# A change to a kernel

A Trainium2 kernel in raw Bass. Each change is traced through the code before it is run; then its result is given, and at the end why.

## The inputs

From the reference program:

~~~python
kernel_name = 'mk_xattn_ffn_d1_seqx_r2_272f84'
~~~

The reference program's inputs, by name, type and shape:

~~~text
x: float32 [2, 1024, 2048]
ctx_4096: float32 [2, 2048, 2048]
L0_xattn_x1_scale: float32 [1]
L0_xattn_x1_zp: float32 [1]
L0_xattn_x2_scale: float32 [1]
L0_xattn_x2_zp: float32 [1]
L0_ffn_W_base: float32 [2048, 2048]
L0_ffn_b_base: float32 [2048]
L0_ffn_W_router: float32 [8, 2048]
L0_ffn_lora_A: float32 [8, 16, 2048]
L0_ffn_lora_B: float32 [8, 2048, 16]
~~~

## The kernel

This version passes the check below. Parts that the changes do not touch are left out, as marked.

~~~python
import concourse.bass as bass
from concourse import mybir
from contextlib import ExitStack
FP32 = mybir.dt.float32
FP16 = mybir.dt.float16
I32 = mybir.dt.int32
U8 = mybir.dt.uint8
ALU = mybir.AluOpType
ACT = mybir.ActivationFunctionType
AX = mybir.AxisListType
P = 128
BATCH = 2
TOKENS = 1024
D = 2048
KT = D // P
JT = D // P
CH = 512
NC = TOKENS // CH
W3 = 342
NCH = 3
QW = NCH * W3
WIDTH = [W3, W3, TOKENS - 2 * W3]
NEED = [3, 6, 8]
RING = 4
NQ = 3
TT = TOKENS // P
E, R = 8, 16
AR = E * R + E
# ... lines 29 to 33 left out
HALF = KT // 2
PAIRS = KT // 2
STEPS = BATCH * JT
GROUPS = [[0, 1, 2]] + [[n] for n in range(3, JT)] + [[JT, JT + 1]] + [[n] for n in range(JT + 2, STEPS)]
ORDER = [(n, c) for c in range(NCH) for n in range(3)]
# ... lines 39 to 52 stand in the diff
PRODUCTS = 7
HOLES = 4
W_SLOTS = 10
PLAIN = NC * JT
DIFF_AT = [2, 3, 4, 6, 7, 8, 10, 11]
# ... lines 58 to 60 left out
MADE_AT = {p: k for k, (p, _, _) in enumerate(MADE)}
# ... lines 62 to 65 left out
def xattn_ffn(nc, x, xT, ctx, s1, z1, s2, z2, w_t, w_n, bias, ar, b_t, outT):
    es = ExitStack()
    with es:
# ... lines 69 to 76 left out
        def small(name, shape, dtype=FP32):
# ... lines 78 to 80 left out
            return place(name, shape, dtype, take(name, n * (2 if dtype == FP16 else 4)))
        XB = [take(f"xb{b}", JT * 2 * TOKENS * 2) for b in range(BATCH)]
        Q = take("q", KT * QW * 2)
# ... lines 84 to 86 left out
        ACC = take("acc", TOKENS * 4)
        XT = take("xt", 3 * TOKENS * 4)
        x2p = [place(f"x2p{b}", [P, JT, 2, TOKENS], FP16, XB[b]) for b in range(BATCH)]
        q1T = [place("q1T0", [P, KT, QW], FP16, XB[1]), place("q1T1", [P, KT, QW], FP16, Q)]
        ROW_AT = [XB[0], XB[1] + KT * QW * 2]
        ROW_SLOTS = [7, 2]
        rows = [[place(f"rows{b}_{s}", [P, D], FP32, ROW_AT[b] + s * D * 4) for s in range(ROW_SLOTS[b])] for b in range(BATCH)]
        q1u = [[place(f"q1u{b}_{s}", [P, D], U8, ROW_AT[b] + ROW_SLOTS[b] * D * 4 + s * D) for s in range(2)] for b in range(BATCH)]
        q1w = [[place(f"q1w{b}_{s}", [P, D // 2], FP16, ROW_AT[b] + ROW_SLOTS[b] * D * 4 + s * D) for s in range(2)] for b in range(BATCH)]
        ar_f = place("ar_f", [P, KT, AR], FP32, ROW_AT[1] + 2 * D * 4 + 2 * D)
        ctx_f = [place(f"ctx_f{s}", [P, KT * P], FP32, C + s * KT * P * 4) for s in range(2)]
        ctx_u = [place("ctx_u0", [P, KT * P], U8, CU), place("ctx_u1", [P, KT * P], U8, XB[1] + JT * 2 * TOKENS * 2 - KT * P)]
        ctx_q = [place(f"ctx_q{s}", [P, KT, P], FP16, CR + s * KT * P * 2) for s in range(NQ)]
        xt = [place(f"xt{s}", [P, TOKENS], FP32, XT + s * TOKENS * 4) for s in range(3)]
        acc = place("acc", [P, TOKENS], FP32, ACC)
        ar_p = [small(f"ar_p{s}", [P, KT, AR1], FP16) for s in range(2)]
        w_p = [[place(f"w_p{s}_{h}", [P, KT, P], FP16, Q + (2 * s + h) * KT * P * 2) for h in range(2)] for s in range(2)]
# ... lines 104 to 109 left out
        natT = place("natT", [3 * TT, BATCH, P], FP32, C + 4 * CH * 4)
        logit = place("logit", [P, TT, E], FP32, C + 4 * CH * 4 + BATCH * P * 4)
        rank = place("rank", [P, TT, E], FP32, C + 4 * CH * 4 + BATCH * P * 4 + TT * E * 4)
        ex = place("ex", [P, TT, E], FP32, C + 4 * CH * 4 + BATCH * P * 4 + 2 * TT * E * 4)
        xd = [place(f"xd{s}", [P, TOKENS], FP32, C + s * TOKENS * 4) for s in range(2)]
        xd_p = [place(f"xd_p{s}", [P, 2, TOKENS], FP16, C + (2 + s) * TOKENS * 4) for s in range(2)]
        w_q = [place(f"w_q{s}", [P, 2, CH], FP32, C + s * 2 * CH * 4) for s in range(4)]
        rstdB = place("rstdB", [P, TOKENS], FP32, CR)
        meanB = place("meanB", [P, TOKENS], FP32, CR + TOKENS * 4)
        shiftB = place("shiftB", [P, TOKENS], FP32, CR + 2 * TOKENS * 4)
        HW_AT = [CU, XT]
        hwT = [[place(f"hwT{b}_{h}", [P, TOKENS], FP16, HW_AT[b] + h * TOKENS * 2) for h in range(2)] for b in range(BATCH)]
        TAIL = CU + 2 * TOKENS * 2
        b_f = [place(f"b_f{s}", [P, P], FP32, TAIL + s * P * 4) for s in range(2)]
        b_p = [[place(f"b_p{s}_{h}", [P, P], FP16, TAIL + 2 * P * 4 + (2 * s + h) * P * 2) for h in range(2)] for s in range(2)]
# ... lines 125 to 128 left out
        w_slot = [place(f"w_slot{s}", [P, 2, 2, CH], FP16, SLOT_AT[s]) for s in range(W_SLOTS - HOLES)]
# ... lines 130 to 133 left out
        ident16 = small("ident16", [P, P], FP16)
        identF = small("identF", [P, P])
        ones16 = small("ones16", [P, P], FP16)
# ... lines 137 to 139 left out
        mean1 = small("mean1", [P, BATCH * TT])
        std1 = small("std1", [P, BATCH * TT])
        lnt = [small(f"lnt{s}", [P, 8, 2]) for s in range(2)]
        par = small("par", [P, 25])
        asum = small("asum", [P, AR])
        nat = small("nat", [P, 2, BATCH * TT])
        nv = small("nv", [P, BATCH, 8, TT])
# ... lines 147 to 164 left out
        hsc = small("hsc", [P, BATCH, 2])
# ... lines 166 to 168 left out
        S1, Z1, S2, Z2 = pc(0), pc(1), pc(2), pc(3)
        IS1, IS2, C1, C2, D1, D2 = pc(4), pc(5), pc(6), pc(7), pc(8), pc(9)
        RC1, RC2, LO1, HI1, LO2, HI2 = pc(10), pc(11), pc(12), pc(13), pc(14), pc(15)
        S12, ND1S, ND2S, DDS, YB = pc(16), pc(17), pc(18), pc(19), pc(20)
        T0, T1, T2, NIS1 = pc(21), pc(22), pc(23), pc(24)
# ... lines 174 to 176 left out
        pair = [es.enter_context(nc.psum_tensor(f"pair{i}", [P, 2 * CH], FP32)) for i in range(4)]
        bank = [pair[i // 2][:, (i % 2) * CH:(i % 2 + 1) * CH] for i in range(8)]
        scratch = nc.dram_tensor("scratch", [8, P], FP32, kind="Internal").ap()
        x_kept = nc.dram_tensor("x_kept", [JT, P, TOKENS], FP32, kind="Internal").ap()
        xd_kept = nc.dram_tensor("xd_kept", [JT, P, 2, TOKENS], FP16, kind="Internal").ap()
        nat_rows = nc.dram_tensor("nat_rows", [BATCH, 3, TOKENS], FP32, kind="Internal").ap()
        def sem(name):
            return es.enter_context(nc.semaphore(name))
# ... lines 185 to 188 left out
        par_step = sem("par_step")
        half_landed = sem("half_landed")
        const_ready = sem("const_ready")
        ones_set = sem("ones_set")
        rows_landed = [[sem(f"rows_landed{b}_{s}") for s in range(ROW_SLOTS[b])] for b in range(BATCH)]
        ln_stat = sem("ln_stat")
        ln_newton = sem("ln_newton")
        ln_var = sem("ln_var")
# ... lines 197 to 202 stand in the diff
        bound_wide = sem("bound_wide")
        bound_turned = sem("bound_turned")
        xscale_ready = sem("xscale_ready")
        ctx_landed = [sem(f"ctx_landed{s}") for s in range(2)]
        ctx_bytes = sem("ctx_bytes")
# ... lines 208 to 247 left out
        spread_landed = [sem(f"spread_landed{b}") for b in range(BATCH + 1)]
# ... lines 249 to 287 left out
        last_ready = [sem(f"last_ready{h}") for h in range(2)]
        p1_copied = sem("p1_copied")
        c_taken = sem("c_taken")
        MEAN, VE, STD, RS, RSX, MR, SH, NSM = range(8)
# ... lines 292 to 297 stand in the diff
            return bank[(6, 0)[c] if b == 0 else (2, 3)[c]]
        def base_bank(m):
            return bank[(5, 7, 6, 0)[m % 4]]
        def bound_bank(i):
            return bank[(4, 6, 6)[i]][:, 0:P]
        def h_bound_bank(b):
            return bank[(1, 0)[b]][:, 3 * P:4 * P]
        def w_row(j, s):
            return w_r[s if j >= 2 else 0]
        def lora_bank(m):
            return bank[(1, 4)[m % 2]] if m < PLAIN else bank[(1, 4, 0)[(m - PLAIN) % 3]]
        PRODUCT_BANK = [2, 3, 5, 7, 6]
        def product_bank(i, p):
            return bank[PRODUCT_BANK[(PRODUCTS * i + p) % 5]]
        def w_of(i, p, part):
            s = (PRODUCTS * i + p) % W_SLOTS
            if s < HOLES:
                return x2p[1][:, 2 * s:2 * s + 2, part, CH:TOKENS]
            return w_slot[s - HOLES][:, part, :, :]
        first, second = slice(0, CH), slice(CH, TOKENS)
# ... lines 318 to 332 left out
        LAST = [slice(h * CH // 2, (h + 1) * CH // 2) for h in range(2)]
        LAST_BANK = [2, 3]
        def kept(n):
            return len([m for m in range(JT, n + 1) if m % 3 == n % 3])
        def wait_ctx(engine, n):
            if n in ON_ACT:
# ... lines 339 to 344 stand in the diff
            def load_rows(T):
# ... lines 346 to 352 stand in the diff
                    return
                sp.dma_start(rows[b][s][:, :], x[T, :, :]).then_inc(rows_landed[b][s], 16)
            def load_ctx(n):
                if n >= 2:
                    sp.wait_ge(ctx_bytes, n - 1)
                sp.dma_start(ctx_f[n % 2][:, :], ctx[n // JT, n % JT, :, :, :].rearrange("p k n -> p (k n)")).then_inc(ctx_landed[n % 2], 16)
            def load_xt(n):
# ... lines 360 to 365 left out
                sp.dma_start(xt[n % 3][:, :], xT[j * P:(j + 1) * P, b * TOKENS:(b + 1) * TOKENS]).then_inc(xt_landed[n % 3], 16)
            load_rows(0)
            load_rows(1)
            load_rows(2)
            load_ctx(0)
            load_rows(3)
            load_rows(4)
            load_ctx(1)
            load_rows(5)
            load_rows(6)
            load_ctx(2)
            load_rows(7)
# ... lines 378 to 380 left out
            load_xt(2)
            load_rows(TT)
            load_rows(TT + 1)
            sp.dma_start(bias_s[:, :], bias).then_inc(par_landed, 16)
# ... lines 385 to 391 stand in the diff
                    load_ctx(n + 3)
                if n in LOAD_AT:
                    load_rows(LOAD_AT[n])
                if n == JT - 1:
                    sp.dma_start(ar_f[:, :, :], ar).then_inc(ar_landed, 16)
            def load_wr(j, s):
                if j >= 2:
                    if j == 2:
                        sp.wait_ge(h_ready, BATCH * TT)
                    sp.wait_ge(w_summed, 2 * j)
                elif 2 * j + s:
# ... lines 403 to 416 left out
            def rows_in(b, c):
# ... lines 418 to 420 left out
                t = slice(c * CH, (c + 1) * CH) if b else slice(0, TOKENS)
                for m, dst in enumerate((rstdB, meanB, shiftB)):
                    sp.dma_start(dst[:, t], nat_rows[b, m:m + 1, t].to_broadcast([P, t.stop - t.start])).then_inc(spread_landed[b + c], 16)
# ... lines 424 to 427 left out
            def store(m):
                b, j, c = out_at(m)
                sp.wait_ge(u_ready, m + 1)
                sp.dma_start(outT[j * P:(j + 1) * P, b * TOKENS + c * CH:b * TOKENS + (c + 1) * CH], u[m % 4][:, :]).then_inc(stored[m % 4], 16)
# ... lines 432 to 453 left out
            def load_wq(i, s):
                if i == 0:
                    sp.wait_ge(xd_stored, 32 * UNITS)
                elif s == 0:
                    sp.wait_ge(s_lo, PRODUCTS * (i - 1) + 5)
                elif s == 1:
                    sp.wait_ge(s_lo, PRODUCTS * (i - 1) + 6)
                elif s == 2:
# ... lines 462 to 479 left out
            sp.wait_ge(stat_ready, BATCH)
# ... lines 481 to 485 left out
            for n in range(STEPS - 3, STEPS):
                sp.wait_ge(x_stored[n % 3], 16 * kept(n))
            sp.wait_ge(lo_done, STEPS)
            sp.wait_ge(acc_done, STEPS)
# ... lines 490 to 502 left out
            for j in range(1, JT):
                if j in DIFF_AT:
                    load_xd(DIFF_AT.index(j))
# ... lines 506 to 524 left out
                if j in DIFF_AT:
                    store_xd(DIFF_AT.index(j))
# ... lines 527 to 555 left out
            for h in range(2):
                sp.wait_ge(last_ready[h], 1)
                t0 = b * TOKENS + c * CH
# ... lines 559 to 562 left out
        def _(act):
# ... lines 564 to 568 left out
            def ln_std_of(g):
                t0, w = LN_GROUPS[g]
                act.wait_ge(ln_var, g + 1)
                A.activation(std1[:, t0:t0 + w], lnt[g % 2][:, 0, 0:w], ACT.Sqrt).then_inc(ln_std, 1)
            def ln_bytes_of(T):
                b = T // TT
                g, m = LN_OF[T]
                act.wait_ge(ln_scale, g + 1)
                if T % TT >= 2:
                    act.wait_ge(q1_turned, T - 1)
                A.activation(q1u[b][T % 2][:, :].rearrange("p (m k e) -> p m e k", e=2, k=P),
                             rows[b][T % ROW_SLOTS[b]][:, :].rearrange("p (m e k) -> p m e k", e=2, k=P), ACT.Identity,
                             bias=lnt[g % 2][:, 5, m:m + 1], scale=lnt[g % 2][:, 4, m:m + 1]).then_inc(q1_bytes, 1)
            def ln_copy(T):
# ... lines 583 to 589 stand in the diff
                if n >= NQ:
                    act.wait_ge(y_ready, POS[n - NQ, NCH - 1] + 1)
                A.activation(ctx_q[n % NQ][:, :, :].rearrange("p k n -> p (k n)"), ctx_u[n % 2][:, :], ACT.Identity, bias=LO2).then_inc(ctx_ready_act, 1)
            def col_add_of(n):
                act.wait_ge(col_ready, n + 1)
# ... lines 595 to 606 left out
                    act.wait_ge(acc_done, n)
                A.activation(pair[2][:, :], xt[n % 3][:, :], ACT.Square).then_inc(sq_done, 1)
            ln_std_of(0)
            ln_bytes_of(0)
            act.wait_ge(par_step, 4)
# ... lines 612 to 647 stand in the diff
                    ln_copy(BYTES_AT[n - 1])
                if n == JT + 7:
                    act.wait_ge(ar_scaled, 1)
                    A.activation(ar_p[0][:, :, 0:AR], ar_f[:, :, :], ACT.Copy, scale=asc[:, 0:1]).then_inc(ar_hi, 1)
            def w_sums(j):
# ... lines 653 to 687 left out
            def s_high(i, k):
# ... lines 689 to 691 left out
                if k in SUMS:
                    act.wait_ge(wq_sum, 4 * i + SUMS.index(k) + 1)
# ... lines 694 to 697 left out
                elif g == HOLES:
                    act.wait_ge(w_summed, 2 * JT)
                elif g >= HOLES:
                    act.wait_ge(w_lo, 2 * JT)
                    act.wait_ge(g_ready, (0, 0, 0, PLAIN - 1, PLAIN - 1, PLAIN)[g - HOLES])
                else:
                    act.wait_ge(h_ready, BATCH * TT)
# ... lines 705 to 712 left out
            for b in range(BATCH):
# ... lines 714 to 723 left out
            for n in range(STEPS - 3, STEPS):
# ... lines 725 to 727 left out
            for j in range(1, JT):
# ... lines 729 to 734 left out
                if j in DIFF_AT:
                    xd_high(DIFF_AT.index(j))
# ... lines 737 to 759 left out
        def _(dve):
            V = nc.vector
            def ln_stats_of(T):
                b, s = T // TT, T % 2
                g, m = LN_OF[T]
                t0, w = LN_GROUPS[g]
                row = rows[b][T % ROW_SLOTS[b]]
                if T:
                    dve.wait_ge(rows_landed[b][T % ROW_SLOTS[b]], 16 * ((T % TT) // ROW_SLOTS[b] + 1))
                    for q in range(4):
                        ins = V.bn_stats(stats[s][:, q, :], row[:, q * 512:(q + 1) * 512])
                    ins.then_inc(ln_stat, 1)
                dve.wait_ge(ln_stat, 2 * T + 1)
                V.bn_aggr(mv[g % 2][:, m, :], stats[s][:, :, :].rearrange("p a m -> p (a m)")).then_inc(ln_stat, 1)
# ... lines 774 to 780 stand in the diff
            def ln_scale_of(g):
                t0, w = LN_GROUPS[g]
                n = lnt[g % 2]
                dve.wait_ge(ln_std, g + 1)
                V.reciprocal(n[:, 1, 0:w], std1[:, t0:t0 + w]).then_inc(ln_newton, 1)
                dve.wait_ge(ln_newton, 4 * g + 1)
                V.scalar_tensor_tensor(n[:, 2, 0:w], n[:, 1, 0:w], -0.5, n[:, 1, 0:w], ALU.mult, ALU.mult).then_inc(ln_newton, 1)
                dve.wait_ge(ln_newton, 4 * g + 2)
                V.tensor_tensor(n[:, 2, 0:w], n[:, 2, 0:w], n[:, 0, 0:w], ALU.mult).then_inc(ln_newton, 1)
                dve.wait_ge(ln_newton, 4 * g + 3)
                V.scalar_tensor_tensor(n[:, 3, 0:w], n[:, 2, 0:w], 1.5, n[:, 1, 0:w], ALU.add, ALU.mult).then_inc(ln_newton, 1)
                dve.wait_ge(ln_newton, 4 * g + 4)
                V.tensor_scalar(n[:, 4, 0:w], n[:, 3, 0:w], IS1, None, ALU.mult)
                V.scalar_tensor_tensor(n[:, 6, 0:w], n[:, 3, 0:w], NIS1, mv[g % 2][:, 0:w, 0], ALU.mult, ALU.mult).then_inc(ln_shift, 1)
                dve.wait_ge(ln_shift, g + 1)
                V.tensor_scalar(n[:, 5, 0:w], n[:, 6, 0:w], Z1, None, ALU.add).then_inc(ln_scale, 1)
            def bound(b):
# ... lines 798 to 801 left out
                V.scalar_tensor_tensor(bnd[:, :], std1[:, b * TT:(b + 1) * TT], SQRT_D, bnd[:, :], ALU.mult, ALU.add).then_inc(bound_step, 1)
# ... lines 803 to 805 left out
                V.tensor_scalar(red[:, 1:2], red[:, 0:1], YB, 1e-30, ALU.add, ALU.max).then_inc(bound_step, 1)
# ... lines 807 to 818 left out
            def ctx_ready_of(n):
                dve.wait_ge(ctx_bytes, n + 1)
                if n >= NQ:
                    dve.wait_ge(y_ready, POS[n - NQ, NCH - 1] + 1)
                V.tensor_scalar(ctx_q[n % NQ][:, :, :].rearrange("p k n -> p (k n)"), ctx_u[n % 2][:, :], LO2, None, ALU.add).then_inc(ctx_ready_dve, 1)
            def take_y(n, c):
                at = POS[n, c]
                dve.wait_ge(y_ready, at + 1)
                if c == 0:
                    dve.wait_ge(xt_landed[n % 3], 16 * (n // 3 + 1))
                else:
                    dve.wait_ge(y_taken, POS[n, c - 1] + 1)
                if c == NCH - 1:
                    if n >= 2:
                        dve.wait_ge(col_added, n - 1)
                    V.tensor_scalar(colt[:, n % 2:n % 2 + 1], bank[at % RING][:, WIDTH[c]:WIDTH[c] + 1], ND1S, None, ALU.mult).then_inc(col_ready, 1)
                t = slice(c * W3, c * W3 + WIDTH[c])
                V.scalar_tensor_tensor(xt[n % 3][:, t], bank[at % RING][:, 0:WIDTH[c]], S12, xt[n % 3][:, t], ALU.mult, ALU.add).then_inc(y_taken, 1)
# ... lines 837 to 841 left out
            def acc_of(n):
# ... lines 843 to 848 left out
                else:
                    dve.wait_ge(acc_done, n)
                    V.tensor_tensor(acc[:, :], acc[:, :], pair[2][:, :], ALU.add).then_inc(acc_done, 1)
            V.memset(onesF[:, :], 1.0)
            V.memset(ones16[:, :], 1.0).then_inc(ones_set, 1)
            dve.wait_ge(half_landed, 16)
            for q in range(2):
                V.bn_stats(stats[0][:, q, :], rows[0][0][:, q * 512:(q + 1) * 512])
# ... lines 857 to 860 left out
            for q in range(2, 4):
                ins = V.bn_stats(stats[0][:, q, :], rows[0][0][:, q * 512:(q + 1) * 512])
            ins.then_inc(ln_stat, 1)
            dve.wait_ge(par_turned, 1)
            V.tensor_copy(par[:, 0:4], bank[0][:, 0:4]).then_inc(par_copied, 1)
            dve.wait_ge(par_copied, 1)
            V.reciprocal(IS1, S1)
            V.reciprocal(IS2, S2)
            V.tensor_scalar(C1, Z1, ROUND, ROUND, ALU.add, ALU.subtract)
            V.tensor_scalar(C2, Z2, ROUND, ROUND, ALU.add, ALU.subtract).then_inc(par_step, 1)
            ln_stats_of(0)
            dve.wait_ge(par_step, 1)
            V.tensor_scalar(NIS1, IS1, -1.0, None, ALU.mult)
            V.tensor_scalar(C1, C1, 0.0, 255.0, ALU.max, ALU.min)
# ... lines 875 to 894 stand in the diff
            V.tensor_scalar(T1, T1, 255.0, None, ALU.add)
            V.tensor_tensor(T2, D1, D2, ALU.mult).then_inc(par_step, 1)
            dve.wait_ge(par_step, 6)
            V.tensor_scalar(ND1S, ND1S, -1.0, None, ALU.mult)
            V.tensor_scalar(ND2S, ND2S, -1.0, None, ALU.mult)
            V.scalar_tensor_tensor(T0, T0, 255.0, T1, ALU.add, ALU.mult)
            V.tensor_scalar(DDS, T2, S12, float(D), ALU.mult, ALU.mult).then_inc(par_step, 1)
            dve.wait_ge(par_step, 7)
            V.tensor_scalar(T0, T0, S12, float(D), ALU.mult, ALU.mult).then_inc(par_step, 1)
# ... lines 904 to 923 stand in the diff
                V.memset(ar_p[1][:, :, AR:AR1], 0.0)
                dve.wait_ge(ar_landed, 16)
                V.tensor_reduce(red[:, 0:1], ar_f[:, :, :], AX.XY, ALU.max, apply_absolute_value=True).then_inc(ar_max, 1)
                dve.wait_ge(ar_max, 1)
# ... lines 928 to 939 left out
                V.tensor_scalar(asc[:, 0:1], red[:, 3:4], 2.0 ** 14, None, ALU.mult).then_inc(ar_scaled, 1)
            def ar_low():
                dve.wait_ge(ar_hi, 1)
                V.scalar_tensor_tensor(ar_p[1][:, :, 0:AR], ar_f[:, :, :], asc[:, 0:1],
# ... lines 944 to 961 stand in the diff
                if n == JT + 1:
# ... lines 963 to 975 stand in the diff
                if n == JT:
                    take_y(n + 1, 0)
                else:
                    take_y(n, 1)
                acc_of(n - 1)
                if n == JT:
                    take_y(n, 1)
                else:
                    take_y(n, 2)
                if n in STATS_AT:
                    ln_stats_of(STATS_AT[n])
# ... lines 987 to 994 left out
            lo_of(STEPS - 1)
            acc_of(STEPS - 1)
            def w_bound_of(j):
# ... lines 998 to 1002 left out
                V.tensor_scalar(wsum[:, j:j + 1], w[:, 0, 1:2], w[:, 1, 1:2], -1.0, ALU.add, ALU.mult)
                V.tensor_scalar(w_max[:, 0:1], w[:, 0, 0:1], w[:, 1, 0:1], 1e-30, ALU.add, ALU.max)
# ... lines 1005 to 1033 left out
            dve.wait_ge(stat_ready, BATCH)
            V.tensor_copy(asum[:, :], bank[7][:, 64:64 + AR])
            V.tensor_copy(nat[:, :, :].rearrange("p a g -> p (a g)"), bank[7][:, 0:2 * BATCH * TT]).then_inc(nat_prev, 1)
# ... lines 1037 to 1039 left out
            def natural(b):
                g = slice(b * TT, (b + 1) * TT)
                v = 4 * b - 1
                dve.wait_ge(h_ready, (b + 1) * TT)
                for q, n in enumerate(H_BANKS[b]):
                    t0, t1 = 3 * q, min(3 * q + 3, TT)
                    V.tensor_scalar(nv[:, b, MEAN, t0:t1],
                                    bank[n][:, 0:(t1 - t0) * AR1].rearrange("p (t r) -> p t r", r=AR1)[:, :, AR],
                                    xs[:, b, 1:2], 1.0 / D, ALU.mult, ALU.mult)
                V.tensor_scalar(nv[:, b, VE, :], nat[:, 1, g], 1.0 / D, EPS, ALU.mult, ALU.add).then_inc(nat_step, 1)
# ... lines 1050 to 1061 left out
                V.tensor_scalar(nv[:, b, MR, :], nv[:, b, MR, :], -0.5, 1.5, ALU.mult, ALU.add).then_inc(route_step, 1)
# ... lines 1063 to 1067 left out
                V.tensor_scalar(nv[:, b, SH, :], nat[:, 0, g], ND2S, DDS, ALU.mult, ALU.add)
# ... lines 1069 to 1072 left out
            def route(b):
# ... lines 1074 to 1106 left out
                V.tensor_reduce(tile1[:, 0, :], ex[:, :, :], AX.X, ALU.add).then_inc(route_step, 1)
# ... lines 1108 to 1114 left out
                for t in range(TT):
                    ins = V.tensor_tensor(cent[:, t, :, :], cent[:, t, :, :], ex[:, t, :].unsqueeze(2).to_broadcast([P, E, R]), ALU.mult)
                ins.then_inc(hw_ready, 1)
# ... lines 1118 to 1164 left out
            def out_base(m):
# ... lines 1166 to 1170 left out
                if b == 0:
# ... lines 1172 to 1174 left out
                    V.scalar_tensor_tensor(o[:, :], meanB[:, t], wsum[:, j:j + 1], shiftB[:, t], ALU.mult, ALU.add).then_inc(u_step, 1)
                    dve.wait_ge(u_step, v + 1)
                    V.scalar_tensor_tensor(o[:, :], x2p[0][:, j, 1, t], xs[:, 0, 1:2], o[:, :], ALU.mult, ALU.add).then_inc(u_step, 1)
                    dve.wait_ge(u_step, v + 2)
                    V.scalar_tensor_tensor(o[:, :], x2p[0][:, j, 0, t], xs[:, 0, 1:2], o[:, :], ALU.mult, ALU.add).then_inc(u_step, 1)
                else:
                    dve.wait_ge(xr_landed[m % 4], 16 * ((m - PLAIN) // 4 + 1))
                    v = 3 * PLAIN + 2 * (m - PLAIN)
                    V.scalar_tensor_tensor(o[:, :], meanB[:, t], wsum[:, j:j + 1], o[:, :], ALU.mult, ALU.add).then_inc(u_step, 1)
                    dve.wait_ge(u_step, v + 1)
                    V.tensor_tensor(o[:, :], o[:, :], shiftB[:, t], ALU.add).then_inc(u_step, 1)
            def out_end(m, src, by):
# ... lines 1187 to 1190 left out
                V.scalar_tensor_tensor(s[:, :], src[:, :], by, s[:, :], ALU.mult, ALU.add).then_inc(g_taken, 1)
# ... lines 1192 to 1195 left out
                V.scalar_tensor_tensor(o[:, :], s[:, :], bias_s[:, j:j + 1], o[:, :], ALU.add, ALU.add).then_inc(u_ready, 1)
# ... lines 1197 to 1200 left out
            def xd_of(k):
                dve.wait_ge(xd_landed, 32 * (k + 1))
                V.tensor_tensor(xd[1][:, CH:TOKENS], xd[1][:, CH:TOKENS], xd[0][:, CH:TOKENS], ALU.subtract).then_inc(xd_step, 1)
                dve.wait_ge(xd_step, 3 * k + 1)
                V.tensor_tensor(xd[0][:, CH:TOKENS], xd[0][:, CH:TOKENS], xd[0][:, 0:CH], ALU.subtract).then_inc(xd_step, 1)
                dve.wait_ge(xd_step, 3 * k + 2)
                V.tensor_tensor(xd[0][:, 0:CH], xd[1][:, CH:TOKENS], xd[0][:, 0:CH], ALU.add).then_inc(xd_step, 1)
# ... lines 1208 to 1223 left out
            def quarter_sum(i, k):
# ... lines 1225 to 1232 left out
                if at == 0:
                    ins = V.tensor_tensor(w_q[2][:, :, :], w_q[2][:, :, :], w_q[3][:, :, :], ALU.add)
                elif at == 1:
                    ins = V.tensor_tensor(w_q[2][:, :, :], w_q[2][:, :, :], w_q[0][:, :, :], ALU.subtract)
                elif at == 2:
                    ins = V.tensor_tensor(w_q[0][:, :, :], w_q[3][:, :, :], w_q[2][:, :, :], ALU.subtract)
                else:
                    ins = V.tensor_tensor(w_q[1][:, :, :], w_q[1][:, :, :], w_q[2][:, :, :], ALU.subtract)
                ins.then_inc(wq_sum, 1)
# ... lines 1242 to 1250 left out
            def b2_of(i):
                dve.wait_ge(g_ready, PLAIN + 4 * i)
                for s in range(2):
# ... lines 1254 to 1258 left out
                    ins = V.tensor_tensor(lsc2[:, i % 2, s:s + 1], wsc[:, j, 1, 1:2], hsc[:, 1, 1:2], ALU.mult)
                ins.then_inc(lsc2_ready, 1)
            def take(i, k):
                dst, one, p = ((ct, p1c, 1), (u2, p1c, 2), (u3, u2, 3), (ct, u3, 4), (u2, u2, 4), (ct, u2, 5), (ct, u3, 6))[k]
# ... lines 1263 to 1267 left out
                if k in QUARTER_AT:
                    dve.wait_ge(g_taken, PLAIN + 4 * i + QUARTER_AT.index(k))
                V.tensor_tensor(dst[:, :], one[:, :], product_bank(i, p)[:, :], ALU.add).then_inc(c_taken, 1)
# ... lines 1271 to 1277 left out
            def last_unit():
# ... lines 1279 to 1281 left out
                t = slice(c * CH, (c + 1) * CH)
# ... lines 1283 to 1294 left out
                V.scalar_tensor_tensor(s[:, :], u3[:, :], by, s[:, :], ALU.mult, ALU.add).then_inc(last_step, 1)
# ... lines 1296 to 1299 left out
                V.scalar_tensor_tensor(o[:, :], s[:, :], bias_s[:, j:j + 1], o[:, :], ALU.add, ALU.add).then_inc(last_step, 1)
# ... lines 1301 to 1304 left out
                for h in range(2):
                    t = slice(c * CH + LAST[h].start, c * CH + LAST[h].stop)
                    dve.wait_ge(last_half[h], 1)
                    V.scalar_tensor_tensor(s[:, LAST[h]], bank[LAST_BANK[h]][:, LAST[h]], by, rstdB[:, t], ALU.mult, ALU.mult).then_inc(last_step, 1)
                    dve.wait_ge(last_step, h + 4)
                    V.tensor_tensor(o[:, LAST[h]], o[:, LAST[h]], s[:, LAST[h]], ALU.add).then_inc(last_ready[h], 1)
            w_bound_of(2)
            plain_out(0)
            for j in range(1, JT):
# ... lines 1314 to 1321 left out
                if j in DIFF_AT:
                    xd_of(DIFF_AT.index(j))
                plain_out(2 * j)
                if j in DIFF_AT:
                    xd_low(DIFF_AT.index(j))
# ... lines 1327 to 1356 left out
        def _(pool):
            G = nc.gpsimd
            G.memset(identF[:, :], 1.0).then_inc(pool_step, 1)
            pool.wait_ge(pool_step, 1)
            G.affine_select(out=identF[:, :], in_=identF[:, :], pattern=[[-1, P]], compare_op=ALU.is_equal, fill=0.0,
                            base=0, channel_multiplier=1).then_inc(const_ready, 1)
            G.memset(lower[:, :, :], 1.0).then_inc(pool_step, 1)
            pool.wait_ge(pool_step, 2)
            G.affine_select(out=lower[:, :, :], in_=lower[:, :, :], pattern=[[1, E], [-1, E]], compare_op=ALU.is_gt, fill=0.0,
                            base=0, channel_multiplier=0).then_inc(const_ready, 1)
            def ctx_bytes_of(n):
                pool.wait_ge(ctx_landed[n % 2], 16 * (n // 2 + 1))
                if n >= 2:
                    wait_ctx(pool, n - 2)
                for q in range(4):
# ... lines 1372 to 1380 stand in the diff
                pool.dma_start(scratch[row:row + a, :].rearrange("r p -> (r p)").rearrange("(p a) -> p a", a=a), src).then_inc(out_sem, 16)
                pool.wait_ge(out_sem, count)
                pool.dma_start(spread[:, 0:a * P], scratch[row:row + a, :].rearrange("r p -> (r p)").rearrange("(o q) -> o q", o=1).to_broadcast([P, a * P])).then_inc(in_sem, 16)
            for j in range(JT):
                roundtrip(w_max[:, :], w_bound, j + 1, 4, w_out, w_in, 16 * (j + 1))
        @block.tensor
        def _(pe):
            M = nc.tensor
            pe.wait_ge(const_ready, 1)
            pe.wait_ge(par_wide, 1)
            for i in range(4):
                ins = M.transpose(bank[0][:, i:i + 1], acc[0:1, i * P:(i + 1) * P], identF[0:1, 0:1])
            ins.then_inc(par_turned, 1)
# ... lines 1394 to 1403 stand in the diff
            def row_sum(T):
                b, t = T // TT, T % TT
                pe.wait_ge(q1T_copied, T + 1)
                for k in range(KT):
                    ins = M.matmul(bank[7][:, T:T + 1], q1T[b][:, k, t * P:(t + 1) * P], ones16[:, 0:1], start=(k == 0), stop=(k == KT - 1))
                return ins
            def chunk(n, c):
                b, at = n // JT, POS[n, c]
                if c == 0:
                    wait_ctx(pe, n)
                pe.wait_ge(q1T_copied, b * TT + NEED[c])
                if at >= RING:
                    pe.wait_ge(y_taken, at - RING + 1)
                for k in range(KT):
                    ins = M.matmul(bank[at % RING][:, 0:W3], ctx_q[n % NQ][:, k, :], q1T[b][:, k, c * W3:(c + 1) * W3],
                                   start=(k == 0), stop=(k == KT - 1))
                ins.then_inc(y_ready, 1)
            def stat_sums(b):
                pe.wait_ge(acc_done, (b + 1) * JT)
                for t in range(TT):
                    g = BATCH * TT + b * TT + t
                    ins = M.matmul(bank[7][:, g:g + 1], acc[:, t * P:(t + 1) * P], onesF[:, 0:1], start=True, stop=True)
                ins.then_inc(stat_ready, 1)
            def lora_sums():
                pe.wait_ge(ar_lo, 1)
                for h in range(2):
                    for k in range(KT):
                        ins = M.matmul(bank[7][:, 64:64 + AR], ones16[:, :], ar_p[h][:, k, 0:AR], start=(h == 0 and k == 0), stop=(h == 1 and k == KT - 1))
                ins.then_inc(asum_ready, 1)
# ... lines 1433 to 1470 stand in the diff
                    chunk(n, 1)
                    pe.wait_ge(q1T_copied, ROWS)
                    turn_bound(1)
                    stat_sums(0)
                    chunk(n - 1, 2)
                    chunk(n, 2)
# ... lines 1477 to 1483 stand in the diff
                if n == JT + 5:
                    turn_bound(2)
                if n == JT + 10:
                    lora_sums()
                chunk(n, 2)
                if n - 2 in BYTES_AT:
                    T = BYTES_AT[n - 2]
                    row_sum(T - 1)
                    turn(T)
            def turn_nat(b):
                pe.wait_ge(nat_ready, b + 1)
                M.transpose(nat_bank(b)[0:3 * TT, 0:P], nv[:, b, RSX:SH + 1, :].rearrange("p m t -> p (m t)"), identF[:, :]).then_inc(nat_turned, 1)
            def turn_h(b):
                pe.wait_ge(hw_ready, b + 1)
                for c in range(NC):
                    for q in range(4):
                        ins = M.transpose(h_turned_bank(b, c)[:, q * P:(q + 1) * P], cent[:, 4 * c + q, :, :].rearrange("p e r -> p (e r)"), identF[:, :])
                    ins.then_inc(h_turned, 1)
            def turn_h_bound(b):
# ... lines 1503 to 1505 left out
                M.transpose(h_bound_bank(b), h_wide[:, :], identF[:, :]).then_inc(h_spread, 1)
            def h_products(b):
                for t in range(TT):
# ... lines 1509 to 1516 left out
                    if b == 0 and t == 3:
                        pe.wait_ge(y_taken, len(ORDER))
                        pe.wait_ge(col_ready, STEPS)
                    for q, (xh, ah) in enumerate(((0, 0), (1, 0), (0, 1))):
                        for k in range(KT):
                            ins = M.matmul(h_tile(b, t), x2p[b][:, k, xh, t * P:(t + 1) * P], ar_p[ah][:, k, :],
                                           start=(k == 0 and q == 0), stop=(k == KT - 1 and q == 2))
                    ins.then_inc(h_ready, 1)
            h_products(0)
            pe.wait_ge(lo_done, STEPS)
            h_products(1)
            def lora(m, s, b, t):
                for q, (bh, hh) in enumerate(((0, 0), (0, 1), (1, 0))):
                    ins = M.matmul(lora_bank(m)[:, :], b_p[s][bh][:, :], hwT[b][hh][:, t], start=(q == 0), stop=(q == 2))
                ins.then_inc(g_ready, 1)
            def plain_tile(m):
                b, j, c = out_at(m)
                t = slice(c * CH, (c + 1) * CH)
# ... lines 1535 to 1547 left out
                for k in range(KT):
                    for q, (wh, xh) in enumerate(((0, 0), (0, 1), (1, 0))):
                        M.matmul(base_bank(m)[:, :], w_p[j % 2][wh][:, k, :], x2p[0][:, k, xh, t], start=(k == 0 and q == 0), stop=(k == KT - 1 and q == 2))
# ... lines 1551 to 1557 left out
            def multiply(i, p):
                pe.wait_ge(s_lo, PRODUCTS * i + MADE_AT[p] + 1)
                if i == 0 and p in XD_AT:
                    pe.wait_ge(xd_back[XD_AT.index(p)], 32)
# ... lines 1562 to 1564 left out
                elif g >= 5 and p == 5:
                    pe.wait_ge(p1_copied, i + 1)
                elif g >= 5:
                    pe.wait_ge(c_taken, TAKES * (i if p == 6 else i - 1) + FREED[(p + 2) % PRODUCTS])
                for k in range(HALF):
                    for q, (wh, xh) in enumerate(((0, 0), (0, 1), (1, 0))):
                        ins = M.matmul(product_bank(i, p)[:, :], w_of(i, p, wh)[:, k // 4, (k % 4) * P:(k % 4 + 1) * P], x_of(p, k, xh),
                                       start=(k == 0 and q == 0), stop=(k == HALF - 1 and q == 2))
                ins.then_inc(product, 1)
            def multiply_last():
# ... lines 1575 to 1577 left out
                for h in range(2):
                    for k in range(HALF):
                        for q, (wh, xh) in enumerate(((0, 0), (0, 1), (1, 0))):
                            ins = M.matmul(bank[LAST_BANK[h]][:, LAST[h]], w_of(i, p, wh)[:, k // 4, (k % 4) * P:(k % 4 + 1) * P], x_of(p, k, xh)[:, LAST[h]],
                                           start=(k == 0 and q == 0), stop=(k == HALF - 1 and q == 2))
                    ins.then_inc(last_half[h], 1)
# ... lines 1584 to 1645 left out
~~~

## The check

Each version is built for the chip and then run in the instruction-level simulator with its race detector on. The run must end, and the outputs must be finite and agree with the reference within bounds. A version can fail by a data race, a semaphore race, a deadlock, NaN or inf, wrong values, a read of memory that it has not written, or a refusal by the build. The simulator fills memory that was never written with NaN and refuses most reads of bytes that still belong to an earlier tile.

## Change 1, to the kernel above

~~~diff
--- before.py
+++ after.py
@@ -39,14 +39,16 @@
 ORDER += [(n, c) for g in GROUPS[1:] for c in range(NCH) for n in g]
 POS = {nc_: i for i, nc_ in enumerate(ORDER)}
 ROWS = BATCH * TT
-LN_GROUPS = [(0, 1), (1, 2), (3, 2), (5, 2), (7, 2), (9, 1), (10, 2), (12, 2), (14, 2)]
+LN_GROUPS = [(0, 1), (1, 1), (2, 1), (3, 2), (5, 2), (7, 1), (8, 2), (10, 2), (12, 2), (14, 2)]
 LN_OF = {t0 + m: (g, m) for g, (t0, w) in enumerate(LN_GROUPS) for m in range(w)}
 STATS_AT = {3: 11, 6: 12, 7: 13, 9: 14, 11: 15}
-SCALE_AT = {4: 6, 8: 7, 12: 8}
-STD_AT = {3: 6, 7: 7, 11: 8}
+SCALE_AT = {4: 7, 8: 8, 12: 9}
+STD_AT = {3: 7, 7: 8, 11: 9}
 BYTES_AT = {3: 10, 5: 11, 7: 12, 9: 13, 11: 14, 13: 15}
-LOAD_AT = {6: 12, 8: 13, 10: 14, 12: 15}
-ON_ACT = [1] + list(range(5, STEPS, 2))
+POOL_ROWS = [4, 6]
+POOL_AT = {2: 4, 3: 6}
+LOAD_AT = {4: 11, 6: 12, 8: 13, 10: 14, 12: 15}
+ON_ACT = list(range(2, STEPS, 2))
 ON_DVE = [n for n in range(STEPS) if n not in ON_ACT]
 EXPONENT = 0x7F800000
 UNITS = JT // 2
@@ -197,6 +199,7 @@
         ln_std = sem("ln_std")
         ln_scale = sem("ln_scale")
         q1_bytes = sem("q1_bytes")
+        q1_bytes_pool = sem("q1_bytes_pool")
         q1_turned = sem("q1_turned")
         q1T_copied = sem("q1T_copied")
         bound_step = sem("bound_step")
@@ -292,6 +295,8 @@
         H_BANKS = [[6, 0, 1], [2, 3, 4]]
         def h_tile(b, t):
             return bank[H_BANKS[b][t // 3]][:, (t % 3) * AR1:(t % 3 + 1) * AR1]
+        def turned_bank(T):
+            return bank[5 if T < TT and T % 2 else 6]
         def nat_bank(b):
             return bank[(7, 0)[b]]
         def h_turned_bank(b, c):
@@ -339,6 +344,11 @@
                 engine.wait_ge(ctx_ready_act, ON_ACT.index(n) + 1)
             else:
                 engine.wait_ge(ctx_ready_dve, ON_DVE.index(n) + 1)
+        def wait_bytes(engine, T):
+            if T in POOL_ROWS:
+                engine.wait_ge(q1_bytes_pool, POOL_ROWS.index(T) + 1)
+            else:
+                engine.wait_ge(q1_bytes, T + 1 - len([t for t in POOL_ROWS if t < T]))
         block = es.enter_context(nc.Block())
         @block.sync
         def _(sp):
@@ -346,7 +356,7 @@
                 b = T // TT
                 s, use = T % ROW_SLOTS[b], (T % TT) // ROW_SLOTS[b]
                 if use:
-                    sp.wait_ge(q1_bytes, T - ROW_SLOTS[b] + 1)
+                    wait_bytes(sp, T - ROW_SLOTS[b])
                 if T == 0:
                     sp.dma_start(rows[b][s][:, 0:D // 2], x[T, :, 0:D // 2]).then_inc(half_landed, 16)
                     sp.dma_start(rows[b][s][:, D // 2:D], x[T, :, D // 2:D]).then_inc(rows_landed[b][s], 16)
@@ -385,7 +395,6 @@
             load_ctx(4)
             load_ctx(5)
             load_rows(TT + 2)
-            load_rows(TT + 3)
             for n in range(3, STEPS):
                 load_xt(n)
                 if n + 3 < STEPS:
@@ -583,7 +592,7 @@
                 b, t = T // TT, T % TT
                 act.wait_ge(q1_turned, T + 1)
                 A.activation(q1T[b][:, :, t * P:(t + 1) * P].rearrange("p (m e) t -> p m e t", e=2),
-                             bank[6].bitcast(U8).rearrange("p (m t e) -> p m e t", m=PAIRS, e=2),
+                             turned_bank(T).bitcast(U8).rearrange("p (m t e) -> p m e t", m=PAIRS, e=2),
                              ACT.Identity, bias=LO1).then_inc(q1T_copied, 1)
             def ctx_act_of(n):
                 act.wait_ge(ctx_bytes, n + 1)
@@ -612,36 +621,39 @@
             ln_std_of(1)
             ln_copy(0)
             ln_bytes_of(1)
+            ln_std_of(2)
+            ln_copy(1)
             ln_bytes_of(2)
-            ln_copy(1)
-            ctx_act_of(1)
-            ln_std_of(2)
             ln_copy(2)
+            ln_std_of(3)
             ln_bytes_of(3)
-            ln_bytes_of(4)
+            ctx_act_of(2)
             ln_copy(3)
-            ln_std_of(3)
+            ln_std_of(4)
             ln_copy(4)
             ln_bytes_of(5)
-            ln_bytes_of(6)
+            ln_std_of(5)
             ln_copy(5)
-            ln_std_of(4)
             ln_bytes_of(7)
             ln_copy(6)
+            ln_copy(7)
+            ln_std_of(6)
             ln_bytes_of(TT)
-            ln_copy(7)
-            ln_std_of(5)
-            ln_bytes_of(TT + 1)
+            ctx_act_of(4)
             for n in range(STEPS):
                 col_add_of(n)
                 hi_of(n)
                 if n in STD_AT:
                     ln_std_of(STD_AT[n])
                 sq_of(n)
-                if n + 3 in ON_ACT:
+                if n == 0:
+                    ln_copy(TT)
+                if n == 1:
+                    ln_bytes_of(TT + 1)
+                if n + 3 in ON_ACT and n + 3 > 4:
                     ctx_act_of(n + 3)
-                if n in (0, 1):
-                    ln_copy(TT + n)
+                if n == 2:
+                    ln_copy(TT + 1)
                 if n in BYTES_AT:
                     ln_bytes_of(BYTES_AT[n])
                 if n - 1 in BYTES_AT:
@@ -774,7 +786,8 @@
                 if m < w - 1:
                     return
                 if g >= 2:
-                    dve.wait_ge(q1_bytes, LN_GROUPS[g - 1][0])
+                    for last in range(LN_GROUPS[g - 2][0], LN_GROUPS[g - 1][0]):
+                        wait_bytes(dve, last)
                 dve.wait_ge(ln_stat, 2 * T + 2)
                 V.tensor_copy(mean1[:, t0:t0 + w], mv[g % 2][:, 0:w, 0])
                 V.tensor_scalar(lnt[g % 2][:, 0, 0:w], mv[g % 2][:, 0:w, 1], EPS, None, ALU.add).then_inc(ln_var, 1)
@@ -875,20 +888,36 @@
             V.tensor_scalar(C2, C2, 0.0, 255.0, ALU.max, ALU.min).then_inc(par_step, 1)
             dve.wait_ge(par_step, 2)
             ln_scale_of(0)
+            V.tensor_tensor(S12, S1, S2, ALU.mult)
             V.tensor_scalar(LO1, C1, -1.0, None, ALU.mult)
             V.tensor_scalar(LO2, C2, -1.0, None, ALU.mult).then_inc(par_step, 1)
             dve.wait_ge(const_ready, 2)
             V.tensor_copy(ident16[:, :], identF[:, :]).then_inc(par_step, 1)
             ln_stats_of(1)
+            ln_scale_of(1)
             ln_stats_of(2)
-            for b in range(BATCH):
-                V.memset(q1T[b][:, :, TOKENS:QW], 1.0)
-            ln_scale_of(1)
-            V.tensor_tensor(S12, S1, S2, ALU.mult)
+            ln_scale_of(2)
+            ctx_ready_of(0)
+            ln_stats_of(3)
+            ln_stats_of(4)
+            ctx_ready_of(1)
+            ln_scale_of(3)
+            ln_stats_of(5)
+            ln_stats_of(6)
+            take_y(0, 0)
+            ln_scale_of(4)
+            take_y(1, 0)
+            ln_stats_of(7)
+            ln_scale_of(5)
+            take_y(2, 0)
+            ln_stats_of(TT)
             V.tensor_tensor(D1, Z1, C1, ALU.subtract)
             V.tensor_tensor(D2, Z2, C2, ALU.subtract)
             V.scalar_tensor_tensor(T0, Z1, -1.0, Z1, ALU.mult, ALU.max)
-            V.scalar_tensor_tensor(T1, Z2, -1.0, Z2, ALU.mult, ALU.max).then_inc(par_step, 1)
+            V.scalar_tensor_tensor(T1, Z2, -1.0, Z2, ALU.mult, ALU.max)
+            for b in range(BATCH):
+                ins = V.memset(q1T[b][:, :, TOKENS:QW], 1.0)
+            ins.then_inc(par_step, 1)
             dve.wait_ge(par_step, 5)
             V.tensor_tensor(ND1S, D1, S12, ALU.mult)
             V.tensor_tensor(ND2S, D2, S12, ALU.mult)
@@ -904,20 +933,6 @@
             dve.wait_ge(par_step, 8)
             V.scalar_tensor_tensor(YB, T0, -1.0, T0, ALU.mult, ALU.max).then_inc(par_step, 1)
             dve.wait_ge(par_step, 9)
-            ctx_ready_of(0)
-            ln_stats_of(3)
-            ln_stats_of(4)
-            ln_scale_of(2)
-            ln_stats_of(5)
-            ln_stats_of(6)
-            take_y(0, 0)
-            take_y(1, 0)
-            ln_scale_of(3)
-            ctx_ready_of(2)
-            ln_stats_of(7)
-            ln_stats_of(TT)
-            take_y(2, 0)
-            ln_scale_of(4)
             bound(0)
             def ar_bound():
                 V.memset(ar_p[0][:, :, AR:AR1], 1.0)
@@ -944,18 +959,17 @@
                                        ar_p[0][:, :, 0:AR], ALU.mult, ALU.subtract).then_inc(ar_lo, 1)
             ln_stats_of(TT + 1)
             take_y(0, 1)
+            ln_scale_of(6)
+            take_y(1, 1)
             xscale(0)
-            take_y(1, 1)
             take_y(2, 1)
-            ln_scale_of(5)
             take_y(0, 2)
             ctx_ready_of(3)
-            ln_stats_of(TT + 2)
             take_y(1, 2)
             lo_of(0)
             take_y(2, 2)
             acc_of(0)
-            ctx_ready_of(4)
+            ln_stats_of(TT + 2)
             lo_of(1)
             acc_of(1)
             for n in range(3, STEPS):
@@ -963,13 +977,14 @@
                     take_y(n, 1)
                     xscale(1)
                     take_y(n - 1, 2)
+                    ctx_ready_of(n + 2)
                     take_y(n, 2)
                     lo_of(n - 1)
                     acc_of(n - 1)
                     continue
+                take_y(n, 0)
                 if n + 2 in ON_DVE:
                     ctx_ready_of(n + 2)
-                take_y(n, 0)
                 if n in SCALE_AT:
                     ln_scale_of(SCALE_AT[n])
                 lo_of(n - 1)
@@ -1372,9 +1387,23 @@
                     c = slice(q * CH, (q + 1) * CH)
                     ins = G.tensor_scalar(ctx_u[n % 2][:, c], ctx_f[n % 2][:, c], IS2, Z2, ALU.mult, ALU.add)
                 ins.then_inc(ctx_bytes, 1)
+            def row_bytes_of(T):
+                b = T // TT
+                g, m = LN_OF[T]
+                pool.wait_ge(ln_scale, g + 1)
+                if T % TT >= 2:
+                    pool.wait_ge(q1_turned, T - 1)
+                byte = q1u[b][T % 2][:, :].rearrange("p (m k e) -> p m e k", e=2, k=P)
+                row = rows[b][T % ROW_SLOTS[b]][:, :].rearrange("p (m e k) -> p m e k", e=2, k=P)
+                for q in range(4):
+                    c = slice(2 * q, 2 * q + 2)
+                    ins = G.tensor_scalar(byte[:, c, :, :], row[:, c, :, :], lnt[g % 2][:, 4, m:m + 1], lnt[g % 2][:, 5, m:m + 1], ALU.mult, ALU.add)
+                ins.then_inc(q1_bytes_pool, 1)
             pool.wait_ge(par_step, 1)
             for n in range(STEPS):
                 ctx_bytes_of(n)
+                if n in POOL_AT:
+                    row_bytes_of(POOL_AT[n])
             def roundtrip(src, done, value, row, out_sem, in_sem, count):
                 a = src.shape[1]
                 pool.wait_ge(done, value)
@@ -1394,10 +1423,12 @@
             pe.wait_ge(par_step, 4)
             def turn(T):
                 b = T // TT
-                pe.wait_ge(q1_bytes, T + 1)
-                if T >= 1:
+                wait_bytes(pe, T)
+                if T >= TT:
                     pe.wait_ge(q1T_copied, T)
-                dst = bank[6].bitcast(FP16)
+                elif T >= 2:
+                    pe.wait_ge(q1T_copied, T - 1)
+                dst = turned_bank(T).bitcast(FP16)
                 for m in range(PAIRS):
                     ins = M.transpose(dst[:, m * P:(m + 1) * P], q1w[b][T % 2][:, m * P:(m + 1) * P], ident16[:, :])
                 ins.then_inc(q1_turned, 1)
@@ -1433,38 +1464,44 @@
             def turn_bound(i):
                 pe.wait_ge(bound_wide, i + 1)
                 M.transpose(bound_bank(i), spread[:, 0:P], identF[:, :]).then_inc(bound_turned, 1)
+            def keep_busy(count):
+                for _ in range(count):
+                    M.matmul(bank[4][:, 0:P], ones16[:, :], ones16[:, :], start=True, stop=True)
             turn(0)
             turn(1)
             row_sum(0)
             turn(2)
             row_sum(1)
+            keep_busy(16)
             chunk(0, 0)
+            chunk(1, 0)
             turn(3)
             row_sum(2)
-            chunk(1, 0)
             turn(4)
+            chunk(2, 0)
             row_sum(3)
-            chunk(2, 0)
             turn(5)
             row_sum(4)
             turn(6)
             row_sum(5)
             chunk(0, 1)
+            chunk(1, 1)
             turn(7)
             row_sum(6)
+            chunk(2, 1)
             turn_bound(0)
-            chunk(1, 1)
-            chunk(2, 1)
             row_sum(7)
             pe.wait_ge(par_step, 5)
             chunk(0, 2)
+            chunk(1, 2)
             turn(TT)
-            chunk(1, 2)
             chunk(2, 2)
             for n in range(3, STEPS):
                 if n == JT:
                     chunk(n, 0)
                     chunk(n + 1, 0)
+                    row_sum(ROWS - 2)
+                    turn(ROWS - 1)
                     chunk(n, 1)
                     continue
                 if n == JT + 1:
@@ -1477,7 +1514,7 @@
                     row_sum(ROWS - 1)
                     continue
                 chunk(n, 0)
-                if n == 3:
+                if n == 4:
                     row_sum(TT)
                     turn(TT + 1)
                 chunk(n, 1)
~~~

### Trace

1. Hunks in order.
- Constants: LN_GROUPS has ten groups; SCALE_AT/STD_AT are renumbered; rows 4 and 6 go to Pool; LOAD_AT gains 4:11; ON_ACT becomes the even n from 2. BYTES_AT is unchanged.
- New semaphore q1_bytes_pool; `turned_bank` (5 for odd T below 8, else 6); `wait_bytes`.
- SP: row reuse waits through `wait_bytes`; row 11 moves to n=4.
- ACT: reads turned_bank; prologue and loop are reordered.
- DVE: `ln_stats_of` waits per row of group g-2; S12, q1T memsets, ctx_ready, take_y and scales move.
- Pool: `row_bytes_of` for rows 4 and 6.
- PE: `turn` waits change; `keep_busy` on bank 4; chunks reordered; `row_sum(ROWS - 2)`/`turn(ROWS - 1)` added at n == JT; row 9's turn moves to n=4.

2. Do the split byte counts name the right rows? ACT makes bytes in the order 0,1,2,3,5,7,8,9,... Row 5 waits for 6-1=5 (fifth), row 8 for 9-2=7 (seventh), row 15 for 14. Pool counts are 1 for row 4 and 2 for row 6. They match.

3. Is `lnt[g % 2]` reused too soon? Group 5 (row 7) waits for rows 3 and 4: q1_bytes>=4 and q1_bytes_pool>=1. Group 6 waits for rows 5 and 6: q1_bytes>=5 and pool>=2. `mv[g % 2]` is used by DVE only; scale3 precedes stats7 and scale4 precedes stats8. In the loop, scale7 at n=4 precedes stats14 at n=9. Covered.

4. Is the Pool instruction legal? `byte[:, c, :, :]` with c=slice(2q,2q+2) covers m=0..7, every operand is in SBUF, and the fp32-to-u8 form is that of `ctx_bytes_of`. Before row 6 overwrites q1u[0][0], it waits q1_turned>=5, which means turn(4) is done. Its scale and bias wait ln_scale>=5, which is group 4. This closes.

5. Moved parameter reads. `ctx_ready_of(0)` reads LO2 before the wait for par_step 9. ACT waits `par_step, 4` before `ln_std_of(1)`, and DVE's `ln_scale_of(1)` waits ln_std>=2, so LO2 (par_step 3) has completed. S12 carries the same proof. ND1S is first needed at take_y(0,2), after `par_step, 9`. The memsets now carry increment 5, and PE waits for 5 before chunk(0,2), the first chunk to read columns 1024 and 1025.

6. Banks in the prologue. turn(3) overwrites bank 5 after q1T_copied>=2, so row 1 is copied. turn(8) on bank 6 waits 8. ACT finishes ln_copy(7) from bank 5 before sq_of(0) writes pair[2]. `keep_busy` writes bank 4 before turn_bound(0) does, both on PE; nobody reads its result. These are ordered.

7. Does the prologue deadlock? PE runs chunk(0,0), chunk(1,0), turn(3). chunk(0,0) needs three copies, which ACT makes before std3; chunk(1,0) needs ctx_ready_of(1), which follows stats4. DVE's take_y(0,0) then releases scale4. stats7 needs Pool row 4, which needs scale3 and turn(2), both earlier. Row 6 needs scale4 and turn(4). bytes(8) needs scale6 after take_y(0,1), whose chunk(0,1) needs six copies (0..5); ACT has them earlier. ctx_act_of(4) needs y_ready>=8, chunk(1,2), which waits y_taken>=4, met by take_y(0,1). No cycle appears.

8. First loop trips. ACT at n=2 waits q1_turned>=10, produced by PE at n=4 after chunk(4,0). That chunk is at position 12 and needs y_taken>=9, take_y(2,2), placed before the DVE loop; ctx 3 and 4 are ready already. Row 11 is loaded at SP n=4 after bytes(9) at ACT n=1. stats11 at DVE n=3 can therefore finish, then std7, then scale7. A middle trip: ACT n=6 waits turn(11) at PE n=7; ctx 7 comes from DVE n=5 and ctx 6 from ACT n=3. It advances.

9. Last rows on PE. JT=16, ROWS=16. BYTES_AT still ends `13: 15`, and the generic body still ends `if n - 2 in BYTES_AT:` with `row_sum(T - 1)` and `turn(T)`. At n=15, n-2=13 gives row_sum(14), turn(15). Then n=16 takes the JT branch: chunk(16,0), chunk(17,0), row_sum(14), turn(15) again. Is the second turn ordered after the copy of the first?

10. The first turn(15) makes q1_turned 16. ACT's ln_copy(15), at its n=14, waits for 16 and reads bank 6. The second turn(15) waits q1_bytes>=14 (already met) and `pe.wait_ge(q1T_copied, T)`, that is 15: the copy of row 14. Copy 15 would make it 16, for which nothing here waits. It then writes bank 6.

11. Does another wait between them supply the order? row_sum(14) needs q1T_copied>=15. chunk(16,0) needs 11 copies, y_taken>=45 (take_y(14,2)) and ctx 16, made by ACT at n=13. chunk(17,0) needs y_taken>=46, take_y(15,0), and ctx 17 from DVE at n=15. take_y(14,2) needs col_added>=13, from ACT n=12. In the DVE n=14 body, lo_of(13) and acc_of(13) depend on ACT n=13. At DVE n=15, take_y(15,0) precedes lo_of(14). ctx 17's bytes depend on ctx 15's DVE conversion, not on ln_copy(15). No printed wait reaches ACT's copy.

12. So PE's second write of bank 6 is unordered against ACT's read. The Trainium skill's PSUM page says TensorE writing a bank and quadrant while ScalarE reads it is a collision, with wrong reads possible. Identical rewritten data would not remove that. The repeated row_sum(14) writes the same sum to bank 7. The extra q1_turned increment to 17 disturbs no wait, the largest being 16. turn_bound(1) waits for 16 copies and is safe.

13. Remaining: at DVE n=17, `ctx_ready_of(n + 2)` makes ctx 19 after y_ready covers chunk(16,2), taken just before, so the branch keeps that conversion. The hidden lines are not relied upon. The finding is the duplicated turn(15), unordered on every schedule by the printed waits; no earlier certain fault was found. The forecast is a data race on PSUM bank 6 between PE's second transpose and ACT's copy of row 15.

Verdict before the run: it fails with a data race (chance of passing: 6 in 100).

### Result

The version failed with a data race.

~~~text
PsumBankConflict: PSUM bank conflict (core 0): PE WRITE(pair3) and the earlier Activation READ(pair3) both use PSUM bank 6, partitions 0-31, and nothing orders them: the earlier instruction is Activation instruction #98 and engine PE is only synchronized with Activation instructions through #94.
Prior Instruction I-1133 : ACT Activation wait:S[q1_turned]>=16 out=[dt.float16@q1T1_52_set+896:[[16416, 128], [1026, 16], [1, 128]]] in=[dt.uint8@pair3_set:[[4096, 128], [256, 8], [1, 2], [2, 128]], dt.float32@par_149_set+12:[[25, 128], [1, 1]], 1, 0] func=ActivationFunctionType.Identity  update:S[q1T_copied]++1
Current Instruction I-6756 :  PE Matmult wait:S[q1T_copied]>=15 out=[dt.float16@pair3_set:[[2048, 128], [1, 128]]] in=[dt.float16@ident16_137_set:[[128, 128], [1, 128]], dt.float16@q1w1_1_69_set:[[1024, 128], [1, 128]]] start_tensor_calc=True stop_tensor_calc=True is_transpose=True tile_size=(128, 128) tile_position=(0, 0) 
~~~

## Trying a fix

Steps 9 to 12 found it: I-6756 is the second `turn(15)`, holding only `q1T_copied>=15`, while I-1133 is `ln_copy(15)` reading bank 6. `BYTES_AT` already schedules that turn at `n == 15`, so the two lines added under `n == JT` are the fault and go.

~~~diff
--- before.py
+++ after.py
@@ -1501,6 +1501,4 @@
                     chunk(n, 0)
                     chunk(n + 1, 0)
-                    row_sum(ROWS - 2)
-                    turn(ROWS - 1)
                     chunk(n, 1)
                     continue
~~~

Row 15 is then turned once, and `q1_turned` ends at 16, the largest count any printed wait names. The next printed write of bank 6 is `turn_bound(1)`, behind `q1T_copied>=16`. `row_sum(14)` still runs at `n == 15`, so no sum is lost. The remaining risk is a fault after step 16 that the race hid, such as the moved conversion of ctx 19 or a left-out line; the trace of the printed waits found none. Chance of passing: 88 in 100.

The patched version passed the check.

The pass confirms that the repeated turn was the fault in the simulator; the patched version was not run on a chip. The patch cures it and gives up no overlap, only the two added lines; row 15 keeps its turn at n = 15. "holding only `q1T_copied>=15`" fits the printed instruction, though `turn(15)` also waits q1_bytes>=14, which gives no order here. No other printed place needs mending.

## Why change 1 failed

The rule is in the message and on the PSUM page of the Trainium skill: a TensorE write and a ScalarE read of one bank and quadrant must be ordered. That page says the hardware does not arbitrate, so equal bytes do not excuse the overlap. Before the change each row was turned once, in order, so a wait for T copies covered the reader of the preceding turn.

On a chip the result could be wrong if the two overlap; not run.

The trace in hindsight. The forecast was right; steps 9 to 11 decided it.

One loose word, in step 13: "the branch keeps that conversion". The conversion of ctx 19 on DVE is new in this branch, since 19 was in the old `ON_ACT`; the wait count given there is sound.

The patched version, which differs only by the two deleted lines, also settles the doubts closed in steps 2 to 8 for the simulator, among them the split byte counts, the `lnt` reuse and the prologue order. Step 6 on bank 4 and step 12 on q1_turned covered printed users only.

To carry over. When a special-case branch gains a step from a software-pipelined loop, list which trip already issues it. A repeated transpose whose wait counts only copies of earlier rows does not wait for the reader of its own first result.
